# A change to a kernel

A Trainium2 kernel in raw Bass. Each change is traced through the code before it is run; then its result is given, and at the end why.

## The inputs

From the reference program:

~~~python
kernel_name = 'mk_gnn_preln_d2_gnn_r8_4a36c8'
~~~

The reference program's inputs, by name, type and shape:

~~~text
x: float32 [6250, 128]
src: int32 [100000]
dst: int32 [100000]
edge_type_16: int32 [100000]
L0_gnn_basis1: float32 [8, 128, 128]
L0_gnn_w_comp1: float32 [16, 8]
L0_gnn_loop_w1: float32 [128, 128]
L0_gnn_bias1: float32 [128]
L0_gnn_basis2: float32 [8, 128, 128]
L0_gnn_w_comp2: float32 [16, 8]
L0_gnn_loop_w2: float32 [128, 128]
L0_gnn_bias2: float32 [128]
L1_gnn_W1: float32 [128, 128]
L1_gnn_a1_src: float32 [4, 32]
L1_gnn_a1_dst: float32 [4, 32]
L1_gnn_b1: float32 [128]
L1_gnn_g1: float32 [128]
L1_gnn_beta1: float32 [128]
L1_gnn_W2: float32 [128, 128]
L1_gnn_a2_src: float32 [4, 32]
L1_gnn_a2_dst: float32 [4, 32]
L1_gnn_b2: float32 [128]
L1_gnn_g2: float32 [128]
L1_gnn_beta2: float32 [128]
~~~

## The kernel

This version passes the check below. Parts that the changes do not touch are left out, as marked.

~~~python
import concourse.bass as bass
from concourse import mybir
from contextlib import ExitStack
N = 6250
E = 100000
D = 128
NR = 16
NBAS = 8
P = 128
NW = 49
NPAD = NW * P
LASTROWS = N - (NW - 1) * P
RF = 112
TPR = 7
RL = TPR * P
# ... lines 16 to 21 left out
CW = 136
GR = 64
SR = 64
TG = 64
TW = 132
TQ = 4
NTQ = 8
SRR = 15
NROW = NPAD + P
FIRST = 96
EVERY = 9
NK = (NS - 1 - FIRST) // EVERY + 1
TAIL = 1
NTURN = NK + TAIL
NKP = 96
NSG = 16
BIG = 1.0e30
EPS = 1e-5
LOOK, LAG = 8, 2
HS = NS // 2
HW = NW // 2
SLOW_STORES = (24, 30)
# ... lines 44 to 52 stand in the diff
WEIGHTS = {b + 1 + i: (j, i) for j, (b, _, _) in enumerate(CLOSE) for i in range(14)}
MIXED, CLOSED, BANK_OF, BATCH_OF = {}, {}, {}, {}
for j, (b, k0, k1) in enumerate(CLOSE):
    free = [s for s in range(b + 15, NS) if s % CH in PLACES]
    for k in range(k0, k1):
        BATCH_OF[k], BANK_OF[k] = j, 7 if free[k - k0] % CH < 14 else 5
        MIXED[free[k - k0]], CLOSED[free[k - k0] + 6] = k, k
AHEAD = 16
CK = [(4 * k, min(4 * k + 4, NW)) for k in range(13)]
NPAIR = (NW + 1) // 2
PAIRS_A = (6, 14, 22)
STORED = ((0, 8), (8, 16), (16, 24), (24, 32), (32, 40), (40, 46), (46, 49))
def pairs_by_scalar(n):
    return sum(q < n for q in PAIRS_A)
def counted(text, first=1):
    return {name: first + i for i, name in enumerate(text.split())}
CONST = counted("ones zero ident iota identb hm0 hm1 hm2 hm3 hm negs ios tri sli")
FLAGV = counted("dF tF lF sum flag")
MIXV = counted("mkb mkh w0 c0 wdg0 w1 c1 wdg1")
TABV = counted("dF sF gF tF lF wf0 wf1 wff nwc cin rs ce cs wb cemax " + " ".join(f"sel{b} pm{b}" for b in range(TPR)) +
               " ti0 th0 tl0 lb gid slh slk sli slb wbi wbs wb2 wbf wb2l il0 dl0 il1 dl1 ofs0 ofs1"
               " av avc cnt0 cnt ge pwk pwk1 win win1 win2 ord owr odr odx left pwl rstw rsta rstx rstd"
               " src cont0 pfr cont1 cont pbr rows as0 ad0 as1 ad1")
# ... lines 76 to 95 left out
def build(nc, I, out, dbg=None):
# ... lines 97 to 103 left out
    with ctx:
# ... lines 105 to 108 left out
        Tt = [nc.dram_tensor(f"Ttab{l}", [NR * NROW, D], f32).ap() for l in range(2)]
        T2 = [nc.dram_tensor(f"Gtab{l}", [NROW, 132], f32).ap() for l in range(2)]
        X1D = nc.dram_tensor("X1D", [NROW, D], f32).ap()
        Wd = [nc.dram_tensor(f"Wrel{l}", [NR, P, P], f32).ap() for l in range(2)]
        SRT = [nc.dram_tensor(f"sorted{k}", [RF * RL + 1, 1], i32).ap() for k in range(3)]
        XA = sb("XA", [P, 2 * 52 * CW])
        Gr = sb("Gr", [P, GR * CW + TG * TW])
        Sr = sb("Sr", [P, SR * P])
# ... lines 117 to 130 left out
        H = sb("H", [P, 4, P])
# ... lines 132 to 140 left out
        wc = sb("wc", [P, 2, NR * NBAS])
# ... lines 142 to 164 left out
        const, ready = sem("const"), sem("cleared")
        flat_dst, flat_sem = sem("flat_dst"), sem("flat")
# ... lines 167 to 169 left out
        mixv = Steps(sem("mix_vector"), MIXV)
        mixp, mixa = sem("mix_products"), sem("mix_evicted")
        wrel = [sem(f"wrel{l}") for l in range(2)]
        wall_sem = [sem(f"wall{l}") for l in range(2)]
# ... lines 174 to 176 left out
        s_const, s_ready, s_row, s_rank, s_sc, s_back = (sem(f"sort_{n}") for n in ("const", "ready", "row", "rank", "scatter", "back"))
# ... lines 178 to 210 left out
        XW, AC = XA[:, 0:52 * CW], XA[:, 52 * CW:2 * 52 * CW]
        xa2 = XA[:, :].rearrange("p (x c) -> p x c", x=2)
        hn, hT = H[:, 0:2, :], H[:, 2:4, :]
        acw = AC[:, :].rearrange("p (w c) -> p w c", c=CW)
# ... lines 215 to 229 left out
        wci = wc[:, :, :].rearrange("p a b -> p (a b)").bitcast(i32)
        WIN, RSTW = wci[0:1, 0:NKP], wci[0:1, NKP:NKP + NW]
        flat = [Gr[0:RF, k * RL:(k + 1) * RL] for k in range(9)]
        fsi, fdi, fri, fni = [x.bitcast(i32) for x in flat[0:4]]
        dF, sF, gF, lF, tF = flat[4:9]
        small = Gr[0:RF, 9 * RL:9 * RL + 64]
        iosS = Gr[:, 9 * RL + 64:9 * RL + 64 + NS]
        tri = Gr[0:RF, 9 * RL + 64 + NS:9 * RL + 64 + NS + RF]
        selt = Gr[0:RF, 9 * RL + 64 + NS + RF:9 * RL + 64 + 2 * NS + RF]
        Pm = Gr[0:RF, 10000:10000 + TPR * NS // 2].bitcast(bf16).rearrange("p (b s) -> p b s", b=TPR)
        EB = 10000 + TPR * NS // 2
        spb = [Gr[0:RF, EB + k * (RL // 2):EB + (k + 1) * (RL // 2)].bitcast(bf16) for k in range(3)]
        EI = EB + 3 * RL // 2
        spi = Gr[0:RF, EI:EI + RL].bitcast(i32)
        wbi = Gr[0:RF, EI + RL:EI + RL + 7].bitcast(i32)
        wbf = Gr[0:RF, EI + RL + 7:EI + RL + 14]
        wb2 = Gr[0:RF, EI + RL + 14:EI + RL + 28].bitcast(bf16)
        slb = Gr[0:RF, EI + RL + 28:EI + RL + 32].bitcast(bf16)
        sli = Gr[0:RF, EI + RL + 32:EI + RL + 39].bitcast(i32)
        slh = Gr[0:RF, EI + RL + 39:EI + RL + 46].bitcast(i32)
# ... lines 250 to 259 left out
        f_db, f_k, f_rk = (Gr[0:RF, 9904 + k * RL:9904 + (k + 1) * RL] for k in range(3))
        f_lt = Gr[0:RF, 9904 + 3 * RL:9904 + 3 * RL + RF]
        f_eq = Gr[0:RF, 9904 + 3 * RL + RF:9904 + 3 * RL + 2 * RF]
        f_t, f_j, f_x = sF, gF, lF
        f_cmp = Sr[0:RF, 4608:4608 + 4 * RL].bitcast(bf16).rearrange("p (j e) -> p j e", j=8)
# ... lines 265 to 272 left out
        TB = [Sr[:, (j + 1) * 2048:(j + 2) * 2048] for j in range(3)]
# ... lines 274 to 282 left out
        REST = E - (RF - 1) * RL
# ... lines 284 to 307 left out
        def off(e, reg, top):
            return e.snap(reg, min_val=0, max_val=top)
        TBV = []
        for u in range(NW + NTURN):
# ... lines 312 to 320 left out
        def wait_root(e, sem_, k):
            e.wait_ge(sem_, k)
# ... lines 323 to 327 left out
        def rank(e):
            flagged = e.alloc_register("unsorted")
            e.reg_load(flagged, flag[0:1, 0:1])
            with e.If_ne(flagged, 0):
# ... lines 332 to 336 left out
                def one_row(r):
# ... lines 338 to 347 left out
                    for g in range(RL // 8):
                        e.tensor_tensor(f_cmp, f_k.unsqueeze(1).to_broadcast([RF, 8, RL]),
                                        f_t[:, 8 * g:8 * g + 8].unsqueeze(2).to_broadcast([RF, 8, RL]), ALU.is_lt)
# ... lines 351 to 364 left out
        def rows(e):
            flagged = e.alloc_register("unsorted")
            e.reg_load(flagged, flag[0:1, 0:1])
            with e.If_ne(flagged, 0):
                with e.Fori(0, RF - 1) as r:
                    e.wait_ge(s_ready, 1)
                    e.sem_clear(s_ready)
                    e.dma_start(f_db.bitcast(i32), i_dst[bass.ds(r * RL, RL)].partition_broadcast(RF)).then_inc(s_row, 16)
                e.wait_ge(s_ready, 1)
                e.sem_clear(s_ready)
                e.dma_start(f_db[:, 0:REST].bitcast(i32), i_dst[(RF - 1) * RL:E].partition_broadcast(RF)).then_inc(s_row, 16)
        def reorder(e):
            flagged = e.alloc_register("unsorted")
            e.reg_load(flagged, flag[0:1, 0:1])
            with e.If_ne(flagged, 0):
                e.iota(f_j, pattern=[[1, RL]], base=0, channel_multiplier=0, allow_small_or_imprecise_dtypes=True)
# ... lines 381 to 388 left out
                with e.Fori(0, RL) as j:
                    for k, x in enumerate((f_k.bitcast(i32), fsi, fdi, fri)):
                        e.tensor_copy(f_one[:, k:k + 1], x[:, bass.ds(j, 1)])
                    e.drain()
                    for k in range(3):
                        e.indirect_dma_start(out=SRT[k][0:RF * RL, :], out_offset=bass.IndirectOffsetOnAxis(ap=f_one[:, 0:1], axis=0),
                                             in_=f_one[:, 1 + k:2 + k], in_offset=None).then_inc(s_sc, 16)
                    e.drain()
                e.dma_start(SRT[1][RF * RL:RF * RL + 1, :], fdi[RF - 1:RF, RL - 1:RL]).then_inc(s_sc, 16)
                e.wait_ge(s_sc, 16 * (3 * RL + 1))
                for t, k, o in ((fsi, 0, 0), (fdi, 1, 0), (fri, 2, 0), (fni, 1, 1)):
                    e.dma_start(t, SRT[k][o:o + RF * RL, :].rearrange("(p j) a -> p (j a)", j=RL)).then_inc(s_back, 16)
                e.wait_ge(s_back, 64)
            e.nop().then_inc(sorted_, 1)
        def rest(e, body, name):
            flagged = e.alloc_register(f"{name}_windows_left")
            e.reg_load(flagged, left[0:1, 0:1])
# ... lines 406 to 409 left out
        def rest_vector(e, i, ra, rd):
# ... lines 411 to 413 left out
            e.reg_load(ra, RSTA[0:1, bass.ds(i, 1)])
            win = AC[:, bass.ds(e.snap(ra, min_val=0, max_val=NW * CW), P)]
            e.tensor_scalar(out=hn[:, 0, :], in0=win, scalar1=0.0, scalar2=None, op0=ALU.max).then_inc(s_fv, 1)
            turn()
            e.tensor_copy(hT[:, 0, :], B[5][:, 0:P]).then_inc(s_fv, 1)
            for k in range(4):
                turn()
                e.tensor_copy(TB[0][:, k * 512:(k + 1) * 512], B[3][:, :]).then_inc(s_fv, 1)
# ... lines 422 to 427 left out
        def rest_tensor(e, i, ra, rd):
# ... lines 429 to 432 left out
            e.transpose(B[5][:, 0:P], hn[:, 0, :], ident[:, :]).then_inc(s_ft, 1)
# ... lines 434 to 438 left out
        def rest_store(e, i, ra, rd):
            e.reg_load(rd, RSTD[0:1, bass.ds(i, 1)])
            e.wait_ge(s_fd, 1)
            e.sem_clear(s_fd)
            e.dma_start(rows_of(1, bass.ds(e.snap(rd, min_val=0, max_val=NPAD), P)),
                        TB[0]).then_inc(s_fs, 16)
        def rest2_vector(e, i, ra, rd):
# ... lines 446 to 448 left out
            e.reg_load(ra, RSTA[0:1, bass.ds(i, 1)])
            e.reg_load(rd, RSTX[0:1, bass.ds(i, 1)])
# ... lines 451 to 467 left out
            e.tensor_scalar(out=hn[:, 0, :], in0=XT[0], scalar1=r, scalar2=m, op0=ALU.mult, op1=ALU.add)
            e.drain()
            e.tensor_scalar(out=hn[:, 0, :], in0=hn[:, 0, :], scalar1=0.0, scalar2=None, op0=ALU.max).then_inc(s_fv, 1)
# ... lines 471 to 483 left out
        def rest2_tensor(e, i, ra, rd):
# ... lines 485 to 488 left out
            e.transpose(B[5][:, 0:P], hn[:, 0, :], ident[:, :]).then_inc(s_ft, 1)
            turn()
            e.matmul(B[3][:, 0:CW], hT[:, 0, :], wx[0][:, :], start=True, stop=True).then_inc(s_ft, 1)
        def rest2_store(e, i, ra, rd):
            e.reg_load(rd, RSTD[0:1, bass.ds(i, 1)])
# ... lines 494 to 498 left out
        def rest3_vector(e, i, ra, rd):
            e.reg_load(ra, RSTW[0:1, bass.ds(i, 1)])
            w = off(e, ra, NW)
            weighed(e, NTURN, w)
# ... lines 503 to 508 left out
        def rest3_scalar(L):
            def body(e, i, ra, rd):
                e.reg_load(ra, RSTW[0:1, bass.ds(i, 1)])
                e.wait_ge(s_fa, 1)
                e.sem_clear(s_fa)
                e.activation(AC[:, bass.ds(off(e, ra, NW) * CW, P)], turning_of(NTURN), ACT.Identity, bias=gcol[:, L, 0:1]).then_inc(s_ft, 1)
            return body
        def rest3_tensor(e, i, ra, rd):
            e.wait_ge(s_fv, 1)
            e.sem_clear(s_fv)
            turn_parts(e, NTURN, turning_of(NTURN)).then_inc(s_fa, 1)
        def parts_of(k):
            if k < LASTK:
                return part[:, :, k % 2, :]
            return Gr[:, 2 * (k - LASTK) * P:2 * (k - LASTK + 1) * P].rearrange("p (x f) -> p x f", x=2)
# ... lines 524 to 532 left out
        def turning_of(k):
            return B[BANK_OF[k]][:, 3 * P:4 * P] if k < LASTK else B[(3, 4, 0)[(k - LASTK) % 3]][:, 0:P]
# ... lines 535 to 539 left out
        def wait_turn_read(e, u):
            if u < NW + NTURN:
                e.wait_ge(row_mm, 5 * (u + 1))
            else:
                e.wait_ge(px, u - NW - NTURN + 1)
        def tables_vector(e):
# ... lines 546 to 551 left out
            then(e.tensor_copy(sF, fsi), "sF")
            yield
            then(e.tensor_copy(gF, fri), "gF")
# ... lines 555 to 651 left out
            then(e.tensor_copy(WIN, PWK), "win")
            after("win")
            then(e.scalar_tensor_tensor(out=WIN[:, 1::3], in0=PWK[:, 1::3], scalar=float(NW + 1), in1=PWK[:, 1::3], op0=ALU.is_ge, op1=ALU.add), "win1")
            then(e.tensor_scalar(out=WIN[:, 2::3], in0=PWK[:, 2::3], scalar1=float(NW), scalar2=None, op0=ALU.min), "win2")
# ... lines 656 to 671 left out
            yield "early"
            e.wait_ge(ta.sem, ta.at("gid1"))
            then(e.tensor_scalar(out=SRC[:, :], in0=GID[:, 0:NT], scalar1=4, scalar2=None, op0=ALU.arith_shift_right), "src")
# ... lines 675 to 689 left out
            for l in range(2):
                for k, n in enumerate(("as", "ad")):
                    then(e.tensor_scalar(out=ab[:, l, 4 * k:4 * k + 4], in0=hm[:, :], scalar1=acol[:, l, k:k + 1], scalar2=None, op0=ALU.mult), f"{n}{l}")
                yield
        def onward_vector(e, k, wregs):
            u = NW + k
            if k % 8 == 0:
                e.wait_ge(tv.sem, tv.at("rstd"))
                e.reg_load(wregs, OWR[0:1, k:k + 8])
# ... lines 699 to 701 left out
            for i in range(5):
                if i == 4:
# ... lines 704 to 707 left out
                    e.tensor_tensor(AC[:, bass.ds(off(e, wregs[k % 8], NW * CW), P)], B[3 + (5 * k + i) % 2][:, 0:P], rb[1][:, :],
# ... lines 709 to 711 left out
        def outward_vector(e, k, wregs, xregs):
            u = NW + NTURN + k
            j = u % 2
            if k % 8 == 0:
                e.reg_load(wregs, ORD[0:1, k:k + 8])
                e.reg_load(xregs, ODX[0:1, k:k + 8])
# ... lines 718 to 722 left out
            e.scalar_tensor_tensor(
                out=XT[k % 3], in0=AC[:, bass.ds(off(e, wregs[k % 8], 50 * CW), P)], scalar=0.0,
                in1=X0[:, bass.ds(off(e, xregs[k % 8], (NW - 1) * P), P)], op0=ALU.max, op1=ALU.add).then_inc(x1_made, 1)
# ... lines 726 to 728 left out
            e.wait_ge(out_norm, 2 * k + 1)
            e.bn_aggr(mv[:, j, :], st6[:, j, :]).then_inc(out_norm, 1)
            e.wait_ge(out_norm, 2 * k + 2)
            e.tensor_scalar(out=rstd[:, j:j + 1], in0=mv[:, j, 1:2], scalar1=EPS, scalar2=None, op0=ALU.add).then_inc(out_var, 1)
            yield
            yield
            e.wait_ge(out_root, k + 1)
            e.reciprocal(rstd[:, j:j + 1], rstd[:, j:j + 1]).then_inc(out_nb, 1)
            e.wait_ge(out_nb, 2 * k + 1)
            e.scalar_tensor_tensor(out=nb[:, j:j + 1], in0=mv[:, j, 0:1], scalar=-1.0, in1=rstd[:, j:j + 1],
                                   op0=ALU.mult, op1=ALU.mult).then_inc(out_nb, 1)
            yield
            turned_copy(e, u)
            yield
            yield
            yield
        vpos = {"add": 0, "self": 0}
        def vector(e):
            vregs = [registers(e, f"v{k}", 16) for k in range(2)]
# ... lines 748 to 761 stand in the diff
                                          mkb.unsqueeze(1).to_broadcast([P, NR, NBAS]), ALU.mult), f"w{l}")
                e.wait_ge(mixv.sem, mixv.at(f"w{l}"))
                mixv.done(e.tensor_reduce(out=wcb[l], in_=w3, axis=AX, op=ALU.add), f"c{l}")
# ... lines 765 to 770 stand in the diff
                e.bn_stats(st6[:, w % NST, :], acw[:, w, 0:D]).then_inc(stats, 1)
                e.wait_ge(stats, 2 * w + 1)
                e.bn_aggr(mv[:, w, :], st6[:, w % NST, :]).then_inc(stats, 1)
            def variance(g):
                sl = slice(SG * g, min(SG * g + SG, NW))
                e.wait_ge(stats, 2 * sl.stop)
                e.tensor_scalar(out=rstd[:, sl], in0=mv[:, sl, 1], scalar1=EPS, scalar2=None, op0=ALU.add).then_inc(scaled, 1)
            def scale(g):
                sl = slice(SG * g, min(SG * g + SG, NW))
                e.wait_ge(stat_root, g + 1)
# ... lines 781 to 797 stand in the diff
            rank(e)
            tables = tables_vector(e)
            early = False
            for w in range(-1, NW):
                if w + 1 < NW:
                    turned_copy(e, w + 1)
                if w < 0:
                    continue
                for k in (1, 3):
                    e.wait_ge(row_mm, 5 * w + k + 1)
                    if w >= 3 and k == 1:
                        wait_store(e, w - 3)
                    e.tensor_copy(TB[w % 3][:, k * 512:(k + 1) * 512], B[k][:, :]).then_inc(row_v, 1)
                e.wait_ge(row_mm, 5 * w + 5)
# ... lines 812 to 824 stand in the diff
                    e.wait_ge(params, PARAMS)
                    e.wait_ge(tv.sem, tv.at("rstd"))
                    e.wait_ge(row_v, 3 * NW)
                    e.wait_ge(tg.sem, tg.at("of31"))
                    e.wait_ge(ta.sem, ta.at("oft1"))
                if L == 1:
                    for u in range(NW + NTURN - 3, NW + NTURN):
                        wait_store(e, u)
                    e.memset(x3[:, NW - 1, :], 0.0).then_inc(x0_clear, 1)
                if L == 0:
                    for u in range(NW - 3, NW):
                        wait_store(e, u)
                turn = iter(())
                def start(k):
                    return onward_vector(e, k, wregs) if L == 0 else outward_vector(e, k, wregs, xregs)
                for s in range(-LOOK, NS + LAG):
                    sn = s + LOOK
                    if sn < NS:
                        e.tensor_scalar(out=selr(sn), in0=iota[:, :], scalar1=DL[:, sn:sn + 1], scalar2=None,
                                        op0=ALU.is_equal).then_inc(built_v, 1)
                    sa = s - LAG
                    if sa >= 0:
                        if sa % 16 == 0:
                            e.reg_load(vregs[sa % 32 // 16], OFF[0:1, sa:sa + 16])
# ... lines 849 to 852 left out
                        a = AC[:, bass.ds(off(e, vregs[sa % 32 // 16][sa % 16], NW * CW), P)]
# ... lines 854 to 869 left out
                if L == 0:
# ... lines 871 to 875 left out
                    e.wait_ge(row_self, NTURN)
                    e.wait_ge(row_a, 2 * NW + 4 * NTURN)
                    e.wait_ge(row_mm, 5 * (NW + NTURN))
                    for u in range(NW + NTURN - 3, NW + NTURN):
                        wait_store(e, u)
                    rest(e, rest_vector, "rv")
                else:
                    for _ in zip(*turns):
                        pass
                    e.wait_ge(xw_made, 2 * NTURN)
                    e.wait_ge(px, NTURN)
                    for j in range(3):
                        e.wait_ge(x1_sem[j], 16 * ((NTURN + 2 - j) // 3))
                        e.wait_ge(tg_sem[j], 16 * ((NTURN + 2 - j) // 3))
# ... lines 890 to 897 left out
            for L in range(2):
                gat_vector(e, L, vregs, (wregs, xregs))
        def gat_vector(e, L, vregs, turns):
# ... lines 901 to 1011 left out
            def add(s):
                regs = vregs[s % 32 // 16]
                if s % 16 == 0:
                    e.reg_load(regs, OFF[0:1, s:s + 16])
                if s % CH == 0:
                    t = T + s // CH
                    o = off(e, regs[0], NW * CW)
# ... lines 1019 to 1033 left out
                a = AC[:, bass.ds(off(e, regs[s % 16], NW * CW), CW)]
# ... lines 1035 to 1038 left out
            den, mmx = acw[:, 0:NW, 128:132], acw[:, 0:NW, 132:136]
            als, ald_ = xww[:, 0:NW, 128:132], xww[:, 0:NW, 132:136]
            def weights(j):
# ... lines 1042 to 1047 left out
                if L or j:
                    e.wait_ge(bst_made, L * (NTURN + 1) + (CLOSE[j - 1][2] if j else 0))
# ... lines 1050 to 1060 left out
                yield
                past("neg")
                ev(e.tensor_tensor(F(1)[:, 1], F(1)[:, 1], F(0)[:, 0], ALU.add), "pm")
                yield
                past("pm")
                ev(e.tensor_tensor(largest, F(1)[:, 0], F(1)[:, 1], ALU.max), "mx")
                yield
                past("mx")
                ev(e.tensor_tensor(F(0), F(1), largest.unsqueeze(1).to_broadcast([P, 2, NW, 4]), ALU.subtract), "sub")
                yield
                yield
                yield
                e.wait_ge(end_exp, L * NB + j + 1)
                e.wait_ge(gat_add, L * NS + done[0])
                ev(e.tensor_tensor(largest, den, F(1)[:, 1], ALU.mult), "dn")
                yield
                past("dn")
                ev(e.tensor_tensor(largest, largest, F(1)[:, 0], ALU.add), "dn1")
                yield
# ... lines 1080 to 1087 stand in the diff
                ev(e.tensor_tensor(F(0), F(1), share.unsqueeze(1).to_broadcast([P, 2, NW, 4]), ALU.mult), "al")
                yield
                yield
# ... lines 1091 to 1097 stand in the diff
                    e.reg_load(turns[k // 8 % 2], WIN[0:1, k:k + 8])
                e.wait_ge(endv.sem, endv.at("al", L * NB + j))
                if k < LASTK and n >= 2:
                    e.wait_ge(ot_made, n - 1)
                    e.wait_ge(bst_made, n - 1 + L if k >= 2 else L * (NTURN + 1))
                if n == 0:
                    e.wait_ge(tail_clear, 1)
                ins = weighed(e, k, window_of(k))
                if k >= LASTK:
                    ins._wait_ge(ot_made, n - 2)
                ins.then_inc(o_sum, 1)
            def close(k):
                w = window_of(k)
                ins = e.bn_stats(AC[:, bass.ds(w * CW + P, 6)], AC[:, bass.ds(w * CW, P)])
                ins._wait_ge(ot_made, L * NTURN + k + 1)
                ins.then_inc(bst_made, 1)
            done = [0, 0]
            finish(prep(0))
            for c in range(NC):
# ... lines 1117 to 1144 left out
            for k in range(LASTK, NTURN + 3):
                if k >= LASTK + 3:
                    close(k - 3)
                if k < NTURN:
                    mix(k, NB - 1)
            rest(e, rest3_vector, f"r3v{L}")
            e.wait_ge(bst_made, L * (NTURN + 1) + NTURN)
            e.bn_stats(acw[:, NW - 1, P:P + 6], acw[:, NW - 1, 0:LASTROWS]).then_inc(bst_made, 1)
            e.wait_ge(bst_made, (L + 1) * (NTURN + 1))
            bnv.done(e.bn_aggr(bmv[:, :], acw[:, 0:NW, P:P + 6]), "agg", L)
# ... lines 1155 to 1188 left out
        def tables_scalar(e):
# ... lines 1190 to 1196 left out
            for k, (b0, b1) in enumerate(((0, 4), (4, TPR))):
# ... lines 1198 to 1212 left out
            yield "early"
# ... lines 1214 to 1229 left out
        def onward_scalar(e, k, aregs, dregs):
            u = NW + k
            if k % 8 == 0:
                e.wait_ge(tv.sem, tv.at("rstd"))
                e.reg_load(aregs, ORD[0:1, k:k + 8])
                e.reg_load(dregs, ODR[0:1, k:k + 8])
# ... lines 1236 to 1238 left out
            e.activation(hn[:, u % 2, :], AC[:, bass.ds(off(e, aregs[k % 8], 50 * CW), P)], ACT.Relu).then_inc(hn_made, 1)
            yield
            yield
            for i in range(5):
                if i < 4:
# ... lines 1244 to 1246 left out
                    e.copy(TB[u % 3][:, i * 512:(i + 1) * 512], B[3 + (5 * k + i) % 2][:, :]).then_inc(row_a, 1)
                else:
                    e.wait_ge(row_a, 2 * NW + 4 * k + 4)
                    wait_store(e, u - 1)
                    e.dma_start(rows_of(1, bass.ds(off(e, dregs[k % 8], NPAD), P)), TB[u % 3]).then_inc(tb_sem[u % 3], 16)
                yield
        def outward_scalar(e, k, aregs, dregs):
            u = NW + NTURN + k
            j = u % 2
            if k % 8 == 0:
                e.reg_load(aregs, OWR[0:1, k:k + 8])
                e.reg_load(dregs, ODR[0:1, k:k + 8])
            yield
            yield
            rd = off(e, dregs[k % 8], NPAD)
# ... lines 1262 to 1267 left out
            yield
            e.wait_ge(out_nb, 2 * k + 2)
            e.wait_ge(hn_turned, u - 1)
            e.activation(hn[:, j, :], XT[k % 3], ACT.Relu, bias=nb[:, j:j + 1], scale=rstd[:, j:j + 1]).then_inc(hn_made, 1)
            yield
            yield
            yield
            e.wait_ge(px, k + 1)
            e.wait_ge(xw_made, 2 * k)
            e.copy(XW[:, bass.ds(off(e, aregs[k % 8], NW * CW), CW)], B[3 + k % 2][:, 0:CW]).then_inc(xw_made, 1)
            if k >= 3:
                e.wait_ge(tg_sem[k % 3], 16 * (k // 3))
            e.copy(STG[k % 3], B[3 + k % 2][:, 0:132]).then_inc(xw_made, 1)
            yield
            e.wait_ge(xw_made, 2 * k + 2)
            if k:
                e.wait_ge(tg_sem[(k - 1) % 3], 16 * ((k - 1) // 3 + 1))
            e.dma_start(T2[0][bass.ds(off(e, dregs[k % 8], NPAD), P), :], STG[k % 3]).then_inc(tg_sem[k % 3], 16)
            yield
# ... lines 1287 to 1296 stand in the diff
                if l and k == 0:
                    e.wait_ge(wrel[0], 32)
                e.copy(Sr[:, o + k % 2 * 512:o + k % 2 * 512 + 512], B[7 if l else MIX_BANK[k]][:, :]).then_inc(mixa, 1)
                if k % 2:
                    e.wait_ge(mixa, 4 * l + k + 1)
                    e.dma_start(Wd[l][k // 2 * 8:k // 2 * 8 + 8].rearrange("r (h k) o -> (r h) (k o)", h=16),
                                Sr[:, o:o + 1024]).then_inc(wrel[l], 16)
            def root(g):
                sl = slice(SG * g, min(SG * g + SG, NW))
                e.wait_ge(scaled, 3 * g + 1)
                e.sqrt(rstd[:, sl], rstd[:, sl]).then_inc(stat_root, 1)
            def normed(u):
                if u % SG == 0:
                    e.wait_ge(scaled, 3 * (u // SG) + 3)
                if u >= 2:
                    e.wait_ge(hn_turned, u - 1)
                e.activation(hn[:, u % 2, :], acw[:, u, 0:D], ACT.Relu, bias=nb[:, u:u + 1], scale=rstd[:, u:u + 1]).then_inc(hn_made, 1)
            for k in range(4):
                mixed(0, k)
# ... lines 1316 to 1321 stand in the diff
            normed(0)
            normed(1)
            for w in range(NW):
                for k in (0, 2):
                    e.wait_ge(row_mm, 5 * w + k + 1)
                    if w >= 3 and k == 0:
                        wait_store(e, w - 3)
                    if w == 0 and k == 0:
                        e.wait_ge(ranked, 1)
                    e.copy(TB[w % 3][:, k * 512:(k + 1) * 512], B[k][:, :]).then_inc(row_a, 1)
                if w + 2 < NW:
                    normed(w + 2)
                if w % SG == 3 and w + 5 < NW:
# ... lines 1335 to 1341 stand in the diff
                def start(k):
                    return onward_scalar(e, k, aregs, dregs) if L == 0 else outward_scalar(e, k, aregs, dregs)
                for s in range(-LOOK, NS + LAG):
                    sa = s - LAG
                    if sa >= 0:
                        apos["add"] = L * NS + sa + 1
                        if L == 0 and sa % 16 == 8:
                            next(tables, None)
                        k = (sa + 1 - FIRST) // EVERY
                        if sa + 1 >= FIRST and (sa + 1 - FIRST) % EVERY == 0 and k < NK:
                            finish(turn)
                            turn = start(k)
                            if L == 0:
                                apos["self"] = k
                    next(turn, None)
                finish(turn)
                if L == 0:
                    finish(tables)
# ... lines 1360 to 1373 left out
        def gat_scalar(e, L, wregs):
# ... lines 1375 to 1442 left out
                if t:
                    e.wait_ge(wei_v, L * (4 * NC - 3) + 4 * c)
                then(e.activation(B[6][:, 384:512].rearrange("p (s h) -> p s h", h=4), ee, ACT.Exp), "ep")
                then(e.activation(G3(c, 128, 132), ee, ACT.Exp), "ee")
                tensor_done("far")
                if t:
                    e.wait_ge(gat_scale, 2 * t)
                then(e.copy(scs[:, :], B[7][:, 260:264]), "sc")
                yield
            def weight_exp(j):
                e.wait_ge(endv.sem, endv.at("sub", L * NB + j))
                e.activation(fin[:, 1, :], fin[:, 0, :], ACT.Exp).then_inc(end_exp, 1)
            def turned_rows(k):
                n = L * NTURN + k
                if n == 0:
                    e.wait_ge(tv.sem, tv.at("rstd"))
                    e.wait_ge(params, PARAMS)
                regs = wregs[k // 8 % 2]
# ... lines 1461 to 1467 stand in the diff
                                   bias=gcol[:, L, 0:1])
                ins._wait_ge(o_turned, n + 1)
                ins.then_inc(ot_made, 1)
            finish(prep(0))
            for c in range(NC):
                gen = prep(c + 1) if c + 1 < NC else iter(())
                for i in range(CH):
                    s = c * CH + i
                    if i < 12 or (i >= 14 and i % 2 == 0):
                        next(gen, None)
                    if s - 2 in WEIGHTS and WEIGHTS[s - 2][1] == 6:
                        weight_exp(WEIGHTS[s - 2][0])
                    if s - 2 in MIXED:
                        turned_rows(MIXED[s - 2])
                finish(gen)
            weight_exp(NB - 1)
            for k in range(LASTK, NTURN):
                turned_rows(k)
# ... lines 1486 to 1488 left out
            for k in range(len(CK) + 2):
                if k < len(CK):
# ... lines 1491 to 1496 left out
                    e.activation(rl[:, k % 2, 1, 0:m].rearrange("p (w f) -> p w f", f=P), acw[:, a:b, 0:P], ACT.Exp,
                                 bias=bsc[:, 4:5], scale=bsc[:, 2:3]).then_inc(elu_parts, 1)
                    e.activation(rl[:, k % 2, 0, 0:m].rearrange("p (w f) -> p w f", f=P), acw[:, a:b, 0:P], ACT.Relu,
                                 bias=bsc[:, 4:5], scale=bsc[:, 2:3]).then_inc(elu_parts, 1)
# ... lines 1501 to 1505 left out
        def tables_tensor(e):
# ... lines 1507 to 1533 left out
            for k, (b0, b1) in enumerate(((0, 4), (4, TPR))):
# ... lines 1535 to 1556 left out
            yield "early"
# ... lines 1558 to 1569 left out
        def turned(e, u):
# ... lines 1571 to 1573 left out
            e.transpose(B[5 + u % 2][:, 0:P], hn[:, u % 2, :], ident[:, :]).then_inc(hn_turned, 1)
        def onward_tensor(e, k):
# ... lines 1576 to 1579 left out
            for i in range(5):
# ... lines 1581 to 1591 left out
                if i < 4:
                    if k == 0 and i == 0:
                        e.wait_ge(wall_sem[1], 16)
# ... lines 1595 to 1598 left out
        def outward_tensor(e, k):
            u = NW + NTURN + k
# ... lines 1601 to 1607 left out
            else:
                e.wait_ge(row_a, 2 * NW + 4 * NTURN)
                e.wait_ge(row_self, NTURN)
# ... lines 1611 to 1615 left out
        def tensor(e):
# ... lines 1617 to 1634 left out
            early = False
            e.wait_ge(const, CONST["ident"])
            for w in range(-1, NW):
# ... lines 1638 to 1641 left out
                e.wait_ge(hT_made, w + 1)
                for k in range(5):
                    if w:
                        if k % 2 == 0 and k < 4:
                            e.wait_ge(row_a, 2 * (w - 1) + k // 2 + 1)
                        else:
                            e.wait_ge(row_v, 3 * (w - 1) + {1: 1, 3: 2, 4: 3}[k])
                    elif k == 0:
                        e.wait_ge(mixa, 4)
                        e.wait_ge(flagv.sem, flagv.at("flag"))
                    if k < 4:
                        if w == 0 and k == 0:
                            e.wait_ge(wall_sem[0], 16)
                        e.matmul(B[k][:, :], hT[:, w % 2, :], wl[0][:, k * 512:(k + 1) * 512], start=True, stop=True).then_inc(row_mm, 1)
                    else:
                        if w == 0:
                            e.wait_ge(first_params, 32)
                        e.matmul(B[k][:, 0:P], hT[:, w % 2, :], lw[0][:, :], start=True, stop=True).then_inc(row_mm, 1)
                if 8 <= w < 12:
# ... lines 1661 to 1667 stand in the diff
                banks = RGCN_BANKS[L]
                def start(k):
                    return onward_tensor(e, k) if L == 0 else outward_tensor(e, k)
                if L == 0:
                    e.wait_ge(params, PARAMS)
                    e.wait_ge(row_a, 2 * NW)
                    e.wait_ge(row_v, 3 * NW)
                    e.wait_ge(ta.sem, ta.at("oft1"))
                else:
                    e.wait_ge(rest_done, 1)
                for s in range(-LOOK, NS + LAG):
                    if 0 <= s < NS:
                        if s % 16 == 0:
                            e.reg_load(pregs[s % 32 // 16], OFT[0:1, s:s + 16])
                            e.reg_load(kregs[s % 32 // 16], TIX[:, s:s + 16])
                        if s >= len(banks):
                            e.wait_ge(slot_add, L * NS + s - len(banks) + 1)
                        else:
                            e.wait_ge(built_v, L * NS + s + 1)
                        e.reg_alu(kreg, kregs[s % 32 // 16][s % 16], 1, ALU.max)
                        e.wait_ge(landed[L], kreg)
                        o = off(e, pregs[s % 32 // 16][s % 16], (TG - 1) * P)
# ... lines 1690 to 1716 left out
        def gat_tensor(e, L, pregs):
# ... lines 1718 to 1721 left out
            def prep(c):
# ... lines 1723 to 1730 left out
                for k in range(12):
# ... lines 1732 to 1743 left out
                    if 0 <= g < 8:
                        regs = pregs[g // 4]
                        if g % 4 == 0:
                            e.reg_load(regs, OF3[0:1, c0 + 4 * g:c0 + 4 * g + 16])
# ... lines 1748 to 1754 left out
                        for j in range(4):
                            m = 4 * g + j
                            mm = e.matmul(B[5][:, 12 * m:12 * m + 12], sts[:, g % 2, j * P:(j + 1) * P],
                                          A3[:, bass.ds(off(e, regs[m % 16], 12 * NW), 12)], start=True, stop=True)
# ... lines 1759 to 1792 left out
            def turn_window(k, c):
                n = L * NTURN + k
                e.wait_ge(o_sum, n + 1)
                if k < LASTK:
# ... lines 1797 to 1826 left out
            for k in range(LASTK, NTURN):
                turn_window(k, NC)
            rest(e, rest3_tensor, f"r3t{L}")
            for k, (a, b) in enumerate(CK):
                e.wait_ge(elu_made, 13 * L + k + 1)
                if L == 0:
                    for q in range(a // 2, (b + 1) // 2):
                        if q < 8:
                            e.wait_ge(ot_made, NTURN)
# ... lines 1836 to 1842 left out
                else:
                    if k >= 4:
                        e.wait_ge(y_made, k - 3)
                    else:
                        e.wait_ge(ot_made, 2 * NTURN)
# ... lines 1848 to 1850 left out
        def gpsimd(e):
# ... lines 1852 to 1866 left out
                past(f"hm{h}")
                step(e.memset(hm[32 * h:32 * h + 32, h:h + 1], 1.0))
            past("hm")
            step(e.memset(negs[:, :], -1.0))
            past("negs")
            step(e.iota(iosS, pattern=[[1, NS]], base=0, channel_multiplier=0, allow_small_or_imprecise_dtypes=True))
            past("ios")
            step(e.affine_select(out=tri, in_=ones[0:RF, 0:RF], compare_op=ALU.is_gt, fill=0.0, base=0,
                                 pattern=[[1, RF]], channel_multiplier=-1))
            past("tri")
            step(e.iota(sli, pattern=[[1, TPR]], base=1, channel_multiplier=TPR))
            past("sli")
            for l in range(2):
                n = str(l + 1)
                for dst, src in ((lw[l][:, :], I["L0_gnn_loop_w" + n]), (rb[l][:, :], row(I["L0_gnn_bias" + n])),
                                 (wx[l][:, 0:P], I["L1_gnn_W" + n]),
                                 (acol[:, l, 0:1], col(I[f"L1_gnn_a{n}_src"].rearrange("h f -> (h f)"))),
                                 (acol[:, l, 1:2], col(I[f"L1_gnn_a{n}_dst"].rearrange("h f -> (h f)"))),
# ... lines 1885 to 1891 stand in the diff
            tg.done(e.memset(AC[:, NW * CW:52 * CW], 0.0), "ac")
            e.wait_ge(tv.sem, tv.at("cs"))
            tg.done(e.affine_select(out=small[:, 62:63], in_=ones[0:RF, 0:1], compare_op=ALU.not_equal, fill=BIG, base=-(RF - 1),
                                    pattern=[[0, 1]], channel_multiplier=1), "lastsel")
            for h in range(2):
                e.wait_ge(tv.sem, tv.at(f"il{h}"))
                tg.done(e.tensor_scalar(out=PBR[0:1, hsl[h]], in0=IL[0:1, hsl[h]], scalar1=float(NW), scalar2=None, op0=ALU.min), f"pb{h}")
                e.wait_ge(tg.sem, tg.at(f"pb{h}"))
                tg.done(e.tensor_scalar(out=OFF[0:1, hsl[h]], in0=PBR[0:1, hsl[h]], scalar1=float(CW), scalar2=None, op0=ALU.mult), f"off{h}")
                tg.done(e.tensor_scalar(out=OF3[0:1, hsl[h]], in0=PBR[0:1, hsl[h]], scalar1=12.0, scalar2=None, op0=ALU.mult), f"of3{h}")
            for L in range(2):
                if L == 0:
                    for u in range(NW - 3, NW):
                        wait_store(e, u)
                    e.wait_ge(ta.sem, ta.at("oft1"))
                    e.wait_ge(tv.sem, tv.at("dl1"))
                else:
                    e.wait_ge(rest_done, 1)
# ... lines 1910 to 1919 left out
            for L in range(2):
                T = L * NC
                if L == 0:
                    e.wait_ge(rest_done, 2)
                    e.wait_ge(tv.sem, tv.at("src"))
# ... lines 1925 to 1951 left out
            for t in range(NG, NT):
                e.sem_inc(landed[L], 1)
        def to_slots(e, L, kreg, kregs, oregs):
            for s in range(NGS):
                n = L * NGS + s
                if s % 16 == 0:
                    e.reg_load(kregs, TIX[:, s:s + 16])
                    e.reg_load(oregs, OFT[0:1, s:s + 16])
                if n >= NSG:
                    wait_spread(e, n - NSG)
                if s >= GR:
                    e.wait_ge(gat_mm, L * NS + s - GR + 1)
                e.reg_alu(kreg, kregs[s % 16], 1, ALU.max)
                e.wait_ge(landed[2 + L], kreg)
                o = off(e, oregs[s % 16], (TG - 1) * TW)
                e.dma_start(Gr[:, s % GR * CW:s % GR * CW + TW], TILES[:, bass.ds(o, TW)]).then_inc(spread[n % NSG], 16)
        def sync(e):
            kregs, oregs = registers(e, "tile", 16), registers(e, "place", 16)
# ... lines 1970 to 1992 stand in the diff
                e.wait_ge(row_a, 2 * w + 2)
                e.wait_ge(row_v, 3 * w + 2)
                e.dma_start(rows_of(0, slice(w * P, (w + 1) * P)), TB[w % 3]).then_inc(tb_sem[w % 3], 16)
                if w == 16:
                    e.wait_ge(wrel[1], 32)
                    e.dma_start(wall[1], Wd[1].rearrange("r i o -> i r o")).then_inc(wall_sem[1], 16)
                if w in SLOW_STORES:
                    l = SLOW_STORES.index(w)
                    e.dma_start(rows_of(l, slice(NPAD, NROW)), TB[0]).then_inc(tb_sem[0], 16)
            relay(e, 0)
            e.wait_ge(tv.sem, tv.at("rstd"))
            rest(e, rest_store, "rs")
            e.wait_ge(rest_done, 1)
            e.dma_start(x3[:, 0:NW - 1, :], I["x"][0:(NW - 1) * P, :].rearrange("(w p) f -> p w f", p=P)).then_inc(x2_sem, 16)
            e.wait_ge(x0_clear, 1)
            e.dma_start(x3[0:LASTROWS, NW - 1, :], I["x"][(NW - 1) * P:N, :]).then_inc(x2_sem, 16)
            relay(e, 1)
            rest(e, rest2_store, "r2s")
# ... lines 2011 to 2025 left out
            for k, (a, b) in enumerate(CK):
# ... lines 2027 to 2049 left out
_INS = ['x', 'src', 'dst', 'edge_type_16', 'L0_gnn_basis1', 'L0_gnn_w_comp1', 'L0_gnn_loop_w1', 'L0_gnn_bias1',
# ... lines 2051 to 2053 left out
def kernel(**inputs):
# ... lines 2055 to 2063 left out
    out = nc.dram_tensor("out", (N, D), mybir.dt.float32, kind="ExternalOutput").ap()
# ... lines 2065 to 2067 left out
~~~

## The check

Each version is built for the chip and then run in the instruction-level simulator with its race detector on. The run must end, and the outputs must be finite and agree with the reference within bounds. A version can fail by a data race, a semaphore race, a deadlock, NaN or inf, wrong values, a read of memory that it has not written, or a refusal by the build. The simulator fills memory that was never written with NaN and refuses most reads of bytes that still belong to an earlier tile.

## Change 1, to the kernel above

~~~diff
--- before.py
+++ after.py
@@ -44,9 +44,11 @@
 RGCN_BANKS = ((0, 1, 2), (0, 1, 2, 7))
 PARAMS = 224
 XC = 16
+RS = 96
+LATER = 3
 NST = 33
 SG = 8
-CLOSE = ((239, 0, 17), (399, 17, 34), (558, 34, 52), (668, 52, 64))
+CLOSE = ((239, 0, 17), (399, 17, 34), (558, 34, 52), (668, 52, 64), (736, 64, 72))
 PLACES = (0, 3, 6, 9, 16, 19, 22, 25)
 NB = len(CLOSE) + 1
 LASTK = CLOSE[-1][2]
@@ -748,14 +750,14 @@
             wregs, xregs = registers(e, "vturn", 8), registers(e, "vx", 8)
             for t, v in ((fdi, N), (fni, N)):
                 e.memset(t, v).then_inc(ready, 1)
-            e.memset(acw[:, NW - 1, 0:D], 0.0).then_inc(ready, 1)
             for t, v in ((fsi, 0), (fri, 0)):
                 e.memset(t, v).then_inc(ready, 1)
+            e.memset(acw[:, NW - 1, 0:D], 0.0).then_inc(ready, 1)
             e.wait_ge(const, CONST["ident"])
             mixv.done(e.tensor_reduce(out=mkb, in_=ident[:, :].rearrange("p (b h) -> p b h", b=NBAS), axis=AX, op=ALU.add), "mkb")
             mixv.done(e.tensor_reduce(out=mkh, in_=ident[:, :].rearrange("p (b h) -> p h b", b=NBAS), axis=AX, op=ALU.add), "mkh")
             e.wait_ge(mixv.sem, mixv.at("mkh"))
-            for l in range(2):
+            def weights_of(l):
                 w3 = (hn[:, 0, :], TB[2][:, 1920:2048])[l].rearrange("p (r b) -> p r b", b=NBAS)
                 e.wait_ge(mix_par[l], 32)
                 mixv.done(e.tensor_tensor(w3, wc[:, l, :].rearrange("p (r b) -> p r b", b=NBAS),
@@ -765,6 +767,7 @@
                 e.wait_ge(mixv.sem, mixv.at(f"c{l}"))
                 mixv.done(e.tensor_tensor(wdg[l].rearrange("p (r h) -> p r h", h=16), wcb[l].unsqueeze(2).to_broadcast([P, NR, 16]),
                                           mkh.unsqueeze(1).to_broadcast([P, NR, 16]), ALU.mult), f"wdg{l}")
+            weights_of(0)
             def measure(w):
                 if w % XC == 0:
                     e.wait_ge(x_sem[w // XC], 16)
@@ -781,17 +784,17 @@
                 e.reciprocal(rstd[:, sl], rstd[:, sl]).then_inc(scaled, 1)
                 e.wait_ge(scaled, 3 * g + 2)
                 e.scalar_tensor_tensor(out=nb[:, sl], in0=mv[:, sl, 0], scalar=-1.0, in1=rstd[:, sl], op0=ALU.mult, op1=ALU.mult).then_inc(scaled, 1)
-            for w in range(AHEAD):
-                measure(w)
-            variance(0)
-            scale(0)
-            e.wait_ge(flat_dst, 64)
+            e.wait_ge(flat_dst, 96)
             flagv.done(e.tensor_copy(dF, fdi), "dF")
             flagv.done(e.tensor_copy(tF, fni), "tF")
             e.wait_ge(flagv.sem, flagv.at("tF"))
             flagv.done(e.tensor_tensor(lF, dF, tF, ALU.is_gt), "lF")
             e.wait_ge(flagv.sem, flagv.at("lF"))
             flagv.done(e.tensor_reduce(out=small[:, 0:1], in_=lF, axis=AX, op=ALU.add), "sum")
+            for w in range(AHEAD):
+                measure(w)
+            variance(0)
+            scale(0)
             e.wait_ge(flagp, 1)
             flagv.done(e.tensor_copy(flag[0:1, 0:1], B[1][0:1, 0:1]), "flag")
             e.wait_ge(flagv.sem, flagv.at("flag"))
@@ -812,13 +815,15 @@
                 if w == 0:
                     e.wait_ge(first_params, 32)
                 e.tensor_tensor(acw[:, w, 0:D], B[4][:, 0:P], rb[0][:, :], ALU.add).then_inc(row_v, 1)
+                if w == 4:
+                    weights_of(1)
                 if w + AHEAD < NW:
                     measure(w + AHEAD)
                 if w % SG == 2 and w + 6 < NW:
                     variance((w + 6) // SG)
                 if w % SG == 4 and w + 4 < NW:
                     scale((w + 4) // SG)
-                if w >= 1 and not early:
+                if w >= LATER and not early:
                     early = next(tables) == "early"
             for L in range(2):
                 if L == 0:
@@ -1080,8 +1085,7 @@
                 past("dn1")
                 ev(e.reciprocal(share, largest), "rec")
                 if j == NB - 1:
-                    e.reg_load(vregs[0], WIN[0:1, LASTK:LASTK + 16])
-                    e.reg_load(vregs[1][0:NTURN - LASTK - 16], WIN[0:1, LASTK + 16:NTURN])
+                    e.reg_load(vregs[0][0:NTURN - LASTK], WIN[0:1, LASTK:NTURN])
                 yield
                 past("rec")
                 e.wait_ge(o_sum, L * NTURN + (CLOSE[j - 1][2] if j else 0))
@@ -1091,7 +1095,7 @@
             def window_of(k):
                 if k < LASTK:
                     return off(e, turns[k // 8 % 2][k % 8], NW + 2)
-                return off(e, vregs[(k - LASTK) // 16][(k - LASTK) % 16], NW + 2)
+                return off(e, vregs[0][k - LASTK], NW + 2)
             def mix(k, j):
                 n = L * NTURN + k
                 if k < LASTK and k % 8 == 0:
@@ -1287,10 +1291,11 @@
         apos = {"add": 0, "self": 0}
         def scalar(e):
             aregs, dregs = registers(e, "aturn", 8), registers(e, "arows", 8)
-            for l in range(2):
+            def basis_load(l):
                 n = str(l + 1)
                 e.dma_start(wc[:, l, :], row(I["L0_gnn_w_comp" + n].rearrange("r b -> (r b)"))).then_inc(mix_par[l], 16)
                 e.dma_start(bas[l], I["L0_gnn_basis" + n].rearrange("b (h k) o -> (b h) (k o)", h=16)).then_inc(mix_par[l], 16)
+            basis_load(0)
             def mixed(l, k):
                 o = k // 2 * 1024
                 e.wait_ge(mixp, 4 * l + k + 1)
@@ -1316,6 +1321,7 @@
             root(0)
             e.wait_ge(wrel[0], 32)
             e.dma_start(wall[0], Wd[0].rearrange("r i o -> i r o")).then_inc(wall_sem[0], 16)
+            basis_load(1)
             tables = tables_scalar(e)
             early = False
             e.wait_ge(mixv.sem, mixv.at("c0"))
@@ -1335,7 +1341,7 @@
                     root((w + 5) // SG)
                 if 8 <= w < 12:
                     mixed(1, w - 8)
-                if w >= 1 and not early:
+                if w >= LATER and not early:
                     early = next(tables) == "early"
             for L in range(2):
                 turn = iter(())
@@ -1461,7 +1467,7 @@
                 if k % 8 == 0 and k != LASTK + 8:
                     e.reg_load(regs, WIN[0:1, k:k + 8])
                 if k == LASTK:
-                    e.reg_load(wregs[1], WIN[0:1, k + 8:k + 16])
+                    e.reg_load(wregs[(k // 8 + 1) % 2], WIN[0:1, k + 8:k + 16])
                 if k >= LASTK:
                     e.wait_ge(bst_made, n - 2 + L)
                 ins = e.activation(AC[:, bass.ds(off(e, regs[k % 8], NW + 2) * CW, P)], turning_of(k), ACT.Identity,
@@ -1661,7 +1667,7 @@
                     if w == 8:
                         e.wait_ge(tv.sem, tv.at("rs"))
                     mix(1, w - 8)
-                if w >= 1 and not early:
+                if w >= LATER and not early:
                     early = next(tables) == "early"
             for L in range(2):
                 turn = iter(())
@@ -1885,7 +1891,7 @@
                                  (gcol[:, l, 0:1], col(I["L1_gnn_b" + n])), (gcol[:, l, 1:2], col(I["L1_gnn_g" + n])),
                                  (gcol[:, l, 2:3], col(I["L1_gnn_beta" + n])))[0 if l else 2:]:
                     e.dma_start(dst, src).then_inc(params, 16)
-            e.wait_ge(flat_sem, 64)
+            e.wait_ge(flat_sem, 96)
             e.wait_ge(flagv.sem, flagv.at("flag"))
             reorder(e)
             e.memset(XW[:, 50 * CW:52 * CW], 0.0).then_inc(tail_clear, 1)
@@ -1970,23 +1976,25 @@
             kreg = e.alloc_register("SP_tile")
             def flat_load(t, name, o, sem_):
                 src, r = I[name], REST - o
-                e.dma_start(t[0:RF - 1, :], src[o:o + (RF - 1) * RL].rearrange("(p j) -> p j", j=RL)).then_inc(sem_, 16)
+                e.dma_start(t[0:RS, :], src[o:o + RS * RL].rearrange("(p j) -> p j", j=RL)).then_inc(sem_, 16)
+                e.dma_start(t[RS:RF - 1, :], src[o + RS * RL:o + (RF - 1) * RL].rearrange("(p j) -> p j", j=RL)).then_inc(sem_, 16)
                 e.dma_start(t[RF - 1:RF, 0:r], src[o + (RF - 1) * RL:E].rearrange("(p j) -> p j", p=1)).then_inc(sem_, 16)
             def x_load(k):
                 e.dma_start(acw[:, k * XC:(k + 1) * XC, 0:D], I["x"][k * XC * P:(k + 1) * XC * P, :].rearrange("(w p) f -> p w f", p=P)).then_inc(x_sem[k], 16)
-            x_load(0)
             for k, (t, o) in enumerate(((fdi, 0), (fni, 1))):
                 e.wait_ge(ready, k + 1)
                 flat_load(t, "dst", o, flat_dst)
+            x_load(0)
+            for k, (t, name) in enumerate(((fsi, "src"), (fri, "edge_type_16"))):
+                e.wait_ge(ready, k + 3)
+                flat_load(t, name, 0, flat_sem)
             e.dma_start(lw[0][:, :], I["L0_gnn_loop_w1"]).then_inc(first_params, 16)
             e.dma_start(rb[0][:, :], row(I["L0_gnn_bias1"])).then_inc(first_params, 16)
+            e.wait_ge(wall_sem[0], 16)
             x_load(1)
             x_load(2)
-            e.wait_ge(ready, 3)
+            e.wait_ge(ready, 5)
             e.dma_start(acw[0:LASTROWS, NW - 1, 0:D], I["x"][(NW - 1) * P:N, :]).then_inc(x_sem[3], 16)
-            for k, (t, name) in enumerate(((fsi, "src"), (fri, "edge_type_16"))):
-                e.wait_ge(ready, k + 4)
-                flat_load(t, name, 0, flat_sem)
             e.wait_ge(flagv.sem, flagv.at("flag"))
             rows(e)
             for w in range(NW):
~~~

### Trace

1. The hunks, in order.
 - Constants: `RS = 96` and `LATER = 3` are new. `CLOSE` gains `(736, 64, 72)`, so NB goes from 5 to 6 and LASTK from 64 to 72.
 - Vector start: the memset of `acw[:, NW-1]` moves behind those of `fsi` and `fri`. The l loop becomes `weights_of(l)`, and only `weights_of(0)` is called there.
 - Vector: the flag work moves ahead of `measure(0..15)`, and its wait becomes `flat_dst` 96.
 - Vector window loop: `weights_of(1)` at `w == 4`; tables start at `w >= LATER` (also on scalar and tensor).
 - GAT vector: the tail windows use `vregs[0]` only.
 - Scalar: `basis_load(1)` moves after the `wall[0]` load; `turned_rows` picks its register bank by parity.
 - GpSimd: `flat_sem` 96.
 - Sync: `flat_load` makes three DMAs, the load order changes, and `wall_sem[0]` is awaited before `x_load(1)`.

2. `ready` counts. Vector increments in the order fdi 1, fni 2, fsi 3, fri 4, acw 5. Sync waits `k + 1` (1, 2) for fdi and fni, `k + 3` (3, 4) for fsi and fri, and 5 before the last acw rows. Each number matches its memset.

3. Flat loads. Is 96 the full count? Three DMAs per call, two calls per semaphore: 3 * 2 * 16 = 96 on both `flat_dst` and `flat_sem`. Rows 0..95, 96..110 and 111 cover all 112 partitions. The second source starts at `o + 96*896` and ends at `o + 111*896`, matching the 15 rows. The printed waiters use 96. Other waiters, if any, are in left-out lines.

4. Can `e.wait_ge(wall_sem[0], 16)` on sync close a cycle? `wall[0]` needs `wrel[0]` 32, so it needs `mixed(0, k)`, the products, and `wdg0`, which is made by `weights_of(0)` before anything waits for x. Scalar also passes `root(0)`, which needs `variance(0)`, hence windows 0..15; `x_load(0)` is issued before the wait. The flag sum needs `flat_dst`, issued before it as well. The first need for `x_load(1)` is `measure(16)` in the vector's w = 0, and for `flat_sem` in gpsimd, whose loads are already issued. No cycle appears in the printed lines.

5. `basis_load(1)` is issued on scalar before its window loop, so `mix_par[1]` reaches 32 without anything from the vector's w = 4. `mix(1, 0)` on tensor runs at w = 8, and the vector reaches w = 4 first. Where `bas[1]` lies is left out.

6. `weights_of(1)` itself. Its scratch is unchanged: `w3 = (hn[:, 0, :], TB[2][:, 1920:2048])[l]`. For l = 1 this is the last 128 columns of TB[2], that is Sr columns 8064..8191. Formerly this write came before the row loop, when no window had used TB[2]. Now it comes after the w = 4 add. Which windows own TB[2]? `TB[w % 3]`: windows 2, 5, 8. So at w = 4 the tile still belongs to window 2.

7. Who reads it? Sync issues, for w = 2, `e.dma_start(rows_of(0, ...), TB[w % 3])` after `row_a` 6 and `row_v` 8. That DMA reads all 2048 columns, 1920..2047 included, and increments `tb_sem[2]`. Does the vector know it finished? Its store waits are `if w >= 3 and k == 1: wait_store(e, w - 3)`: at w = 3 store 0, at w = 4 store 1. Store 2 is awaited only at w = 5, after `weights_of(1)`.

8. Could another wait order it indirectly?
 - `row_mm` 25 at w = 4 comes from tensor, which waits on row_a and row_v of window 3 and on `hT_made` 5.
 - Scalar's copies at window 3 awaited store 0; its window 5 copy, the one that waits for store 2, is not needed for `row_mm` 25.
 - `turned_copy(e, 5)` needs hn of window 5, which scalar makes after its window 3 copies, again before any wait for store 2.
 - `measure(16..19)` waits on `x_sem[1]`, filled by a load issued before all stores. Issue order on sync proves nothing about stores 1 and 2 either: the Trainium skill's DMA page says completion is not FIFO per issuing engine and that only the completion semaphore orders the data.
 - `mix_par[1]` belongs to loads issued by scalar before the loop.
 - `tables` starts at w = 3; the first piece waits for flat and sorting data. Its wait lines are partly left out, but the flat data, the flag and the optional reorder do not rest on a row store in the printed text.
 So no printed line orders store 2 before the vector write.

9. Effect. The write of `w1` scratch into TB[2][:, 1920:2048] is concurrent with the DMA read of window 2's rows. Relation 15's columns of window 2 could be stored with weight scratch, and the detector sees a write against an unordered read. Afterwards window 5's k = 3 copy overwrites these columns on the same engine after `c1` was read, so that side is ordered by the `mixv` wait.

10. GAT registers. The former loads need NTURN > 80. The vector load of `NTURN - LASTK` needs at most 16, so NTURN at most 88; NS is left out, so this is not settled here. In `turned_rows`, k = 72 loads `wregs[1]` (72 // 8 = 9) and then `wregs[0]` with 80..87; k = 80 is skipped and uses `wregs[0]`. Consistent.

11. The new `CLOSE` batch: WEIGHTS covers 737..750 and mixing starts at slot 751 or later, past the last step. The preceding batch has 12 turns from slot 683 on; its exact places depend on CH, left out.

12. Weighing: the counts and the start-up order close. The moved `weights_of(1)` meets a live TB[2], and the needed wait for store 2 comes one window too late. This is met in the first phase, on any input. Forecast: a data race between the vector write at w = 4 and the store of window 2.

Verdict before the run: it fails with a data race (chance of passing: 8 in 100).

### Result

The version failed with a data race.

~~~text
RaceCondition: Single-core race (core 0)
WRITE(Sr) without proper synchronization with prior op READ(Sr) that updates tb2 to 16, but this WRITE only waited on tb2 >= 0. The prior op is SDMA packets on HWDGE queue of SP (qSPDynamicHW) engines 0,1,2,3,4,5,6,7,8,9,10,11,12,13,14,15 (#17 on engine 0).
Prior Instruction I-120742 :  SP DMACopy wait:S[row_evicted_vector]>=8 out=[dt.float32@Ttab0_set+524288:[[2048, 128], [1, 2048]]] in=[dt.float32@Sr_set+6144:[[8192, 128], [1, 2048]]] queue=qSPDynamicHW mode=Copy oob_is_err=True cce_op=AluOpType.bypass single_packet=False ant_dge_precooked=True  update:S[tb2]+=16
Current Instruction I-1599 : DVE TensorTensor wait:S[mix_params1]>=32 out=[dt.float32@Sr_set+8064:[[8192, 128], [1, 128]]] in=[dt.float32@wc_set+128:[[256, 128], [1, 128]], dt.float32@XA_set+6688:[[14144, 128], [0, 16], [1, 8]]] op=AluOpType.mult  update:S[mix_vector]++1
~~~

## Trying a fix

Steps 6 to 8 found this fault: I-1599 is the `w1` product of `weights_of(1)` at Sr+8064, I-120742 the store of window 2 from Sr+6144. The repair can make vector wait for `tb2` at 16 before that product; `wait_store(e, 2)` likely does.

~~~diff
--- before.py
+++ after.py
@@ -817,4 +817,5 @@
                 e.tensor_tensor(acw[:, w, 0:D], B[4][:, 0:P], rb[0][:, :], ALU.add).then_inc(row_v, 1)
                 if w == 4:
+                    wait_store(e, 2)
                     weights_of(1)
                 if w + AHEAD < NW:
~~~

Store 2 needs only `row_a` 6 and `row_v` 8, both reached without vector's later work, so the wait closes no cycle. The next `tb2` increment, store 5, needs `row_v` 17, which comes after this wait. Window 5's copy over the scratch follows `c1`. What remains is what this race may have hidden: `LATER = 3` against tensor's wait for `rs` at w = 8, and the new `CLOSE` batch. Passing is likelier than not. Chance of passing: 78 in 100.

The patched version passed the check.

The run, in the simulator, confirms that `wait_store(e, 2)`, whose definition is left out and whose effect the try took as likely, orders the write. It cures the fault. Vector now waits for store 2 one window earlier; its wait at w = 5 is then already met. "Store 2 needs only" is too narrow: sync must first pass its earlier waits, `wall_sem[0]` at 16 among them. No run tested the other hunks alone.

## Why change 1 failed

A tile borrowed as scratch is free for an engine to write only after every earlier DMA that reads those bytes is known to that engine to be complete, here by a wait on its completion semaphore, by that engine or through a chain of waits that reaches it. The Trainium skill's DMA page names the completion semaphore as the ordering a kernel author has. The kernel before the change used the same scratch ahead of the row loop, when no row store had been issued.

On a chip the late store could carry scratch into relation 15's columns of window 2. That depends on timing and is not run.

The trace in hindsight. The forecast made before the run was right. Steps 6 to 8 decided it, and that store 2 is awaited at w = 5 is read from the call `wait_store(e, w - 3)`.

Step 11's "past the last step" holds for the last WEIGHTS step, slot 750; it would be false if read as past the last slot. `MIXED[free[k - k0]]` takes eight free slots for turns 64 to 71, all from `range(b + 15, NS)`, so slots from 751 on must lie below NS. Otherwise the index would fail before any instruction existed.

Steps 3, 4, 5, 8, 10 and 11 leaned partly on left-out lines. The patched version settles the doubts on the load counts, the `wall_sem[0]` wait and the register loads, as far as this check goes.

To carry over. When a block that borrows a tile as scratch moves from start-up into a loop that rotates that tile through DMA stores, find which iteration's store still reads it and whether its completion is awaited before the moved write.
